# A change to a kernel

A Trainium2 kernel in raw Bass. Each change is traced through the code before it is run; then its result is given, and at the end why.

## The inputs

The reference program's inputs, by name, type and shape:

~~~text
x: float32 [16, 512, 128]
adj: float32 [512, 512]
L0_gnn_alpha_train: float32 [512]
L0_gnn_w: float32 [128, 128]
L0_gnn_d: float32 [128]
L0_gnn_fc_in_w: float32 [128, 128]
L0_gnn_fc_in_b: float32 [128]
L1_gnn_W1: float32 [128, 128]
L1_gnn_b1: float32 [128]
L1_gnn_W2: float32 [128, 128]
L1_gnn_b2: float32 [128]
~~~

## The kernel

This version passes the check below. Parts that the changes do not touch are left out, as marked.

~~~python
import math
import numpy as np
import concourse.bass as bass
from concourse import mybir
from contextlib import ExitStack
F32 = mybir.dt.float32
ALU = mybir.AluOpType
ACT = mybir.ActivationFunctionType
AX = mybir.AxisListType
P = 128
N = 512
T = N // P
D = 128
B = 16
C = B * D
# ... lines 16 to 22 stand in the diff
EPS = 2.0 ** -24
LN_EPS = 1e-5
TINY = 1e-34
BIG = 1024.0
# ... lines 27 to 36 left out
INV = 7
def shape_constants():
# ... lines 39 to 42 left out
    sib = np.zeros((P, INV, P))
# ... lines 44 to 46 left out
    return {
        "c_ident": np.concatenate([np.eye(P), np.eye(P)[:, :1]], 1),
        "c_before": (c < k).reshape(P, T * N),
        "c_notafter": (BIG * (c <= k)).reshape(P, T * N),
# ... lines 51 to 58 stand in the diff
    }
class Chain:
    def __init__(self, eng, sem):
        self.eng, self.sem, self.n = eng, sem, 0
# ... lines 63 to 65 left out
    def post(self, ins):
        ins.then_inc(self.sem, 1)
        self.n += 1
    def sync(self):
        self.eng.wait_ge(self.sem, self.n)
# ... lines 71 to 73 left out
    def wait(self, number):
        self.eng.wait_ge(self.sem, number)
    def restart(self):
        self.sync()
        self.eng.sem_clear(self.sem)
        self.n = 0
# ... lines 80 to 82 left out
def wide(ap, n):
    return ap.unsqueeze(2).broadcast_to([ap.shape[0], ap.shape[1], n])
def eig_gnn(nc, x, adj, alpha, w, d, fcw, fcb, W1, b1, W2, b2, consts, out, stop=99):
    ctx = ExitStack()
    with ctx:
        def sb(name, shape):
            return ctx.enter_context(nc.sbuf_tensor(name, shape, F32))
        def sem(name):
            return ctx.enter_context(nc.semaphore(name))
        ps = [ctx.enter_context(nc.psum_tensor(f"ps{i}", [P, N], F32)) for i in range(8)]
        ident = sb("ident", [P, P + 1])
# ... lines 94 to 101 stand in the diff
        before = sb("before", [P, T, N])
        notafter = sb("notafter", [P, T, N])
        ones = sb("ones", [P, P])
# ... lines 105 to 123 left out
        AsT = sb("AsT", [P, T, N])
        UR = sb("UR", [P, 2 * T * N])
        U = UR[:, 0:T * N].rearrange("p (t n) -> p t n", t=T)
        m3 = UR[:, T * N:2 * T * N].rearrange("p (t n) -> p t n", t=T)
        pairs = UR[:, :].rearrange("p (t n s) -> p t n s", t=T, s=2)
# ... lines 129 to 135 stand in the diff
        small = sb("small", [P, 64])
        eye = sb("eye", [P, 2, N // 2])
        Vt = sb("Vt", [P, T, N])
        lam = sb("lam", [P, T])
        junk = sb("junk", [P, N])
# ... lines 141 to 146 left out
        masks_loaded = sem("masks_loaded")
# ... lines 148 to 167 left out
        unit_cleared = sem("unit_cleared")
# ... lines 169 to 183 left out
        s_ready = sem("s_ready")
        panel_ready = sem("panel_ready")
# ... lines 186 to 192 stand in the diff
        tridiagonal_ready = sem("tridiagonal_ready")
        pool_chain = sem("pool_chain")
        vt_zeroed = sem("vt_zeroed")
        merge_chain = sem("merge_chain")
# ... lines 197 to 214 left out
        x_normalised = sem("x_normalised")
        iota_loaded = sem("iota_loaded")
        gram_ready = sem("gram_ready")
        triangles_ready = sem("triangles_ready")
# ... lines 219 to 252 left out
        permutation_ready = sem("permutation_ready")
        sorted_rows_ready = sem("sorted_rows_ready")
# ... lines 255 to 268 left out
        new_vectors_stored = sem("new_vectors_stored")
        BF16 = mybir.dt.bfloat16
        lanes = sb("lanes", [P, 48, T])
        split = ctx.enter_context(nc.sbuf_tensor("split", [P, 4, 2 * T], BF16))
        blocks = sb("blocks", [P, 6, T])
# ... lines 274 to 277 left out
        flat_of = lambda m: m.rearrange("p t n -> p (t n)")
        spare = h[:, 1, T * N // 2:T * N]
        place = 0
        sel, low, nac = [], [], []
        for kind in (sel, low, nac):
# ... lines 283 to 296 stand in the diff
        GROUPS = B // 4
        lnu = AsT[:, 0, 0:6 * GROUPS * T * 4].rearrange("p (q u b) -> p q u b", q=6, b=4)
# ... lines 299 to 304 left out
        couplings4 = base4[:, len(LEVELS):2 * len(LEVELS), :]
        by_group = lambda v: v.rearrange("p (a b) -> p a b", a=T)
        reflectors_t = AsT
        WN, WNt, WB, WBt = (by_group(AsT[:, i, :]) for i in range(T))
        WX, WXt = by_group(leafsel[:, :]), by_group(eye[:, :, :].rearrange("p a b -> p (a b)"))
# ... lines 310 to 321 left out
        NOTE = small[:, 23:24]
# ... lines 323 to 327 left out
        scratch = [junk[:, :], eye[:, :, :].rearrange("p a b -> p (a b)"), leafsel[:, :], iota[:, :]]
# ... lines 329 to 379 left out
        Mrow, AH = before, notafter
# ... lines 381 to 391 left out
        def _(sp):
            sp.dma_start(m1[:, :, :], adj.rearrange("(j p) n -> p j n", p=P)).then_inc(adj_loaded, 16)
            sp.dma_start(ident[:, :], consts["c_ident"]).then_inc(tables_loaded, 16)
            sp.dma_start(lower[:, :], consts["c_lower"]).then_inc(tables_loaded, 16)
            sp.dma_start(al4[:, :], alpha.rearrange("(j p) -> p j", p=P), allow_slow_non_contiguous=True).then_inc(alpha_loaded, 16)
            for dst, src in ((dcol, d), (b1col, b1), (fcbcol, fcb)):
                sp.dma_start(dst[:, :], src.rearrange("(p o) -> p o", o=1)).then_inc(weights_loaded, 16)
            sp.dma_start(b2_r[:, :], b2.partition_broadcast(P)).then_inc(weights_loaded, 16)
            for dst, src in ((wmat, w), (fcw_s, fcw), (W1s, W1), (W2s, W2)):
                sp.dma_start(dst[:, :], src).then_inc(weights_loaded, 16)
# ... lines 402 to 404 left out
            for dst, name in ((base4[:, :, :], "c_base"), (own[:, :, :], "c_own")):
                sp.dma_start(dst, consts[name].rearrange("p (a b) -> p a b", a=dst.shape[1])).then_inc(masks_loaded, 16)
            sp.dma_start(upper[:, :], consts["c_upper"]).then_inc(masks_loaded, 16)
# ... lines 408 to 418 stand in the diff
                sp.wait_ge(result_ready, 4 * (u + 1))
                sp.dma_start(out[4 * grp:4 * grp + 4, m * P:(m + 1) * P, :].rearrange("b p d -> p b d"),
                             xs[:, m, cols].rearrange("p (b d) -> p b d", b=4)).then_inc(result_written, 16)
            sp.wait_ge(result_written, 16 * GROUPS * T)
        @block.tensor
        def _(pe):
# ... lines 425 to 586 left out
            for k in range(N - 1):
# ... lines 588 to 668 left out
                if n_on > 1:
                    pe.wait_ge(y_ready, k + 1)
                    nc.tensor.matmul(ps[3][:, 8:10], ones[:, :], CY, start=True, stop=True).then_inc(cy_ready, 1)
# ... lines 672 to 677 left out
                    next(state, None)
# ... lines 679 to 700 stand in the diff
                        pe.wait_ge(wbw_stored, s)
# ... lines 702 to 739 left out
            def coupling_rows(li):
                b = LEVELS[li]
                pe.wait_ge(couplings_z_ready, li + 1)
                if b < P:
                    nw = T * b
# ... lines 745 to 747 left out
                else:
                    spread(ps[0], lam)
                    spread(ps[1], lanes[:, 0, :]).then_inc(z_rows_ready, 1)
            products = reflector_products()
            for li, b in enumerate(LEVELS):
                final = b == N
                packed = b < P
# ... lines 755 to 770 stand in the diff
                            last = nc.tensor.matmul(ps[0][:, win], split[:, 3, j:j + 1].broadcast_to([P, P]), perm16[:, j, win],
                                                    start=(j == js[0]), stop=(j == js[-1]))
                    last.then_inc(sorted_rows_ready, 1)
                    for half in range(2):
                        for w0, wl, js in windows(b):
                            win = slice(w0, w0 + wl)
                            for part in range(NPART):
                                for j in js:
                                    last = nc.tensor.matmul(
                                        ps[2 + half][:, win],
                                        split[:, part, half * T + j:half * T + j + 1].broadcast_to([P, P]),
# ... lines 782 to 792 stand in the diff
                    js = range(win.start // P, win.stop // P)
# ... lines 794 to 815 left out
                if not final:
# ... lines 817 to 819 left out
                    else:
                        for w0, wl, js in windows(b):
                            win = slice(w0, w0 + wl)
                            for r in js:
# ... lines 824 to 829 stand in the diff
                            if stored:
# ... lines 831 to 852 left out
            def back(u):
# ... lines 854 to 858 left out
                for j in range(T):
# ... lines 860 to 866 stand in the diff
                    if n >= 2:
# ... lines 868 to 898 left out
        def _(pool):
# ... lines 900 to 940 left out
            for k in range(N - 1):
# ... lines 942 to 946 left out
                ts(GT, XN, 0.0, None, ALU.is_gt).then_inc(signs_ready, 1)
                if k < N - 2:
# ... lines 949 to 953 left out
                    tt(BETAQ, erow[:, k:k + 1], RQ, ALU.mult).then_inc(bq_ready, 1)
# ... lines 955 to 957 left out
                if k % PANEL == PANEL - 1:
                    z.restart()
# ... lines 960 to 974 stand in the diff
                    pool.wait_ge(bw_ready, s)
                z.post(tt(WB, WN, couple, ALU.mult))
                tt(WBt, WNt, couple, ALU.mult).then_inc(couplings_ready, 1)
# ... lines 978 to 985 left out
        def _(act):
            act.wait_ge(alpha_loaded, 16)
            nc.scalar.activation(c4[:, 13, :], al4[:, :], ACT.Exp, scale=-1.0).then_inc(gate_exp_ready, 1)
            act.wait_ge(degrees_ready, 1)
            nc.scalar.activation(c4[:, 9, :], c4[:, 8, :], ACT.Sqrt).then_inc(degree_roots_ready, 1)
# ... lines 991 to 1101 left out
            for k in range(N - 1):
# ... lines 1103 to 1127 left out
                if not final:
# ... lines 1129 to 1151 left out
                    nc.scalar.activation(pairs[:, tp, k, 0:1], ident[:, pp:pp + 1], ACT.Identity, scale=U1,
                                         bias=pairs[:, tp, k, 0:1]).then_inc(u_ready, 1)
# ... lines 1154 to 1158 left out
                if stage:
                    kb, step, index, t0, n0 = stage
# ... lines 1161 to 1167 left out
                pass
            if stop <= 2:
# ... lines 1170 to 1175 stand in the diff
                    nc.scalar.activation(WX1, ps[5][:, :], ACT.Copy, scale=-1.0)
                    nc.scalar.activation(WX2, ps[6][:, :], ACT.Copy, scale=-1.0).then_inc(bw_stored, 1)
# ... lines 1178 to 1182 left out
                for grp in range(T):
# ... lines 1184 to 1188 left out
                    nc.scalar.activation(WX2, ps[6][:, :], ACT.Copy, scale=-1.0).then_inc(wuv_stored, 1)
                    yield
                    act.wait_ge(uwuv_ready, grp + 1)
                    for j in range(grp, T):
# ... lines 1193 to 1198 stand in the diff
                used = slice(1, min(T * b, N) + 1)
                nc.scalar.activation(rows[9][:, used], rows[4][:, used], ACT.Sqrt).then_inc(z_roots_ready, 1)
# ... lines 1201 to 1205 left out
                for n in range(NEWTON + 1):
                    act.wait_ge(discriminant_ready, li * (NEWTON + 1) + n + 1)
# ... lines 1208 to 1213 stand in the diff
                for i in range(T):
                    win = window(b, i)
# ... lines 1216 to 1223 stand in the diff
                last.then_inc(new_vectors_stored, 1)
            if stop <= 4:
                return
            def unit_squares(u):
                grp, m, cols = back_unit(u)
                act.wait_ge(means_ready, u + 1)
                for i in range(4):
                    mine = slice(m * C + grp * N + i * D, m * C + grp * N + (i + 1) * D)
                    nc.scalar.activation(m1w[:, m * N + i * D:m * N + (i + 1) * D], hT[:, mine], ACT.Square, bias=lnu[:, 1, u, i:i + 1],
                                         accum_out=lnu[:, 2, u, i:i + 1]).then_inc(unit_squares_ready, 1)
            def unit_deviation(u):
                act.wait_ge(unit_variances_ready, u + 1)
                nc.scalar.activation(lnu[:, 4, u, :], lnu[:, 3, u, :], ACT.Sqrt).then_inc(unit_deviations_ready, 1)
# ... lines 1237 to 1255 left out
        def _(dve):
# ... lines 1257 to 1467 left out
            nc.vector.memset(small[:, 61:62], LN_EPS).then_inc(eps_ready, 1)
            for k in range(N - 1):
# ... lines 1470 to 1479 left out
                    ts(na4, a4, -1.0, None, ALU.mult).then_inc(gate_ready, 1)
                householder(k)
# ... lines 1482 to 1507 stand in the diff
                g(nc.vector.tensor_reduce(dst, scratch, AX.X, ALU.add))
            def own_value(dst, src):
                for j in range(T):
# ... lines 1511 to 1566 stand in the diff
                    nw, z4 = T * b, L(0)
                    lanes_of = lambda i: own_rhs[:, i * nw:(i + 1) * nw].rearrange("p (t c) -> p t c", t=T)
                    table = sel[li].unsqueeze(1).broadcast_to([P, T, b])
# ... lines 1570 to 1580 stand in the diff
            for li, b in enumerate(LEVELS):
                packed = b < P
                nw = T * b if packed else N
# ... lines 1584 to 1588 left out
                blk = lambda i: blocks[:, i, 0:nb]
                each = lambda r: r.rearrange("p (q t) -> p q t", t=b)
# ... lines 1591 to 1599 stand in the diff
                if packed:
                    cuts = ae2[:, cut].rearrange("p (t q) -> p t q", t=T)
# ... lines 1602 to 1634 left out
                else:
                    dve.wait_ge(late_tables_loaded, 16 * 2)
                    for j in range(T):
                        win = window(b, j)
                        g.post(ts(m2w[:, j, win], keyr[:, win], key4[:, j:j + 1], None, ALU.is_lt, ALU.add,
                                  accum_out=r1[:, j:j + 1]))
# ... lines 1641 to 1646 left out
                    for j in range(T):
# ... lines 1648 to 1677 stand in the diff
                g(tt(z2, zs, zs, ALU.mult))
                g(ts(z2, z2, TINY, None, ALU.max))
                zd = row(3)
                dve.wait_ge(sorted_rows_ready, 3 * li + 3)
# ... lines 1682 to 1729 left out
                if packed:
                    most, basis = slice(0, nw - 1), inv[:, 1, 0:nw]
                    g.post(tt(junk[:, 0:nw], ps[4][:, 0:nw], cc, ALU.mult))
                    g(tt(prod[:, most], ps[4][:, 1:nw], after_of(8)[:, most], ALU.mult))
# ... lines 1734 to 1740 stand in the diff
                        win = window(b, r)
                        most = slice(win.start, win.stop - 1)
# ... lines 1743 to 1747 left out
                nc.vector.tensor_copy(NOTE, ones[:, 0:1]).then_inc(basis_ready, 1)
# ... lines 1749 to 1910 left out
                for n in range(NEWTON):
                    secular(t4, gR, gL, True)
                    g(tt(q16, hi, lo, ALU.subtract))
                    g.post(stt(out=neg, in0=q16, scalar=SAFE, in1=neg, op0=ALU.mult, op1=ALU.mult))
# ... lines 1915 to 1920 stand in the diff
                g(tt(x1, t4, act4, ALU.mult))
# ... lines 1922 to 1924 left out
                vectors = weighted[0] if packed else None
# ... lines 1926 to 1936 left out
                ts(L(29), sum1, TINY, None, ALU.max).then_inc(square_lengths_ready, 1)
# ... lines 1938 to 1944 left out
                else:
                    for j in range(T):
                        win = window(b, j)
                        mine = slice(j * P, (j + 1) * P)
# ... lines 1949 to 1951 left out
                if b < N:
# ... lines 1953 to 1956 left out
                    else:
                        for j in range(T):
                            win = window(b, j)
                            g.post(stt(out=m2w[:, j, win], in0=m1[:, j, win], scalar=1.0, in1=ps[2][:, win],
                                       op0=ALU.mult, op1=ALU.mult, accum_out=z4[:, j:j + 1]))
# ... lines 1962 to 1968 stand in the diff
            def back_sums(u):
                grp, m, cols = back_unit(u)
                dve.wait_ge(back_ready, u + 1)
                for i in range(4):
                    mine = slice(grp * N + i * D, grp * N + (i + 1) * D)
                    stt(out=hT[:, m * C + mine.start:m * C + mine.stop], in0=ps[6 + u % 2][:, i * D:(i + 1) * D], scalar=1.0,
                        in1=xs[:, m, mine], op0=ALU.mult, op1=ALU.add, accum_out=lnu[:, 0, u, i:i + 1]).then_inc(back_stored, 1)
# ... lines 1976 to 1980 left out
            dve.wait_ge(x_normalised, T * B)
# ... lines 1982 to 2018 left out
def kernel(**inputs):
# ... lines 2020 to 2022 left out
    arrays, args, consts = {}, [], {}
    for name in _INS:
        a = np.ascontiguousarray(inputs[name])
        arrays[f"in_{name}"] = a
        args.append(nc.dram_tensor(f"in_{name}", a.shape, mybir.dt.from_np(a.dtype), kind="ExternalInput").ap())
# ... lines 2028 to 2030 left out
        consts[name] = nc.dram_tensor(name, a.shape, F32, kind="ExternalInput").ap()
# ... lines 2032 to 2035 left out
~~~

## The check

Each version is built for the chip and then run in the instruction-level simulator with its race detector on. The run must end, and the outputs must be finite and agree with the reference within bounds. A version can fail by a data race, a semaphore race, a deadlock, NaN or inf, wrong values, a read of memory that it has not written, or a refusal by the build. The simulator fills memory that was never written with NaN and refuses most reads of bytes that still belong to an earlier tile.

## Change 1, to the kernel above

~~~diff
--- before.py
+++ after.py
@@ -16,7 +16,7 @@
 STEPS = 8
 BINOMIAL = [[math.comb(n, i) for i in range(STEPS + 1)] for n in range(STEPS + 1)]
 DT = 1.0 / STEPS
-LEVELS = [2, 4, 8, 16, 32, 64, 128, 256, 512]
+LEVELS = [4, 8, 16, 32, 64, 128, 256, 512]
 PACKED = [b for b in LEVELS if b < P]
 PRODUCTS_FROM = 32
 NORMS_FROM = 292
@@ -51,8 +51,12 @@
         "c_iota": np.broadcast_to(np.arange(N)[None], (P, N)),
         "c_base": np.stack([(k[:, :, 0] // b) * b for b in LEVELS] +
                            [0.5 ** 0.5 * (k[:, :, 0] % b == b // 2 - 1) for b in LEVELS] +
-                           [0.5 ** 0.5 * (k[:, :, 0] % b == b // 2) for b in LEVELS], 1).reshape(P, 3 * len(LEVELS) * T),
-        "c_own": np.stack([(p[:, None] // b == q[None] // b) for b in PACKED], 1).reshape(P, len(PACKED) * P),
+                           [0.5 ** 0.5 * (k[:, :, 0] % b == b // 2) for b in LEVELS] +
+                           [k[:, :, 0] % 2 == 0], 1).reshape(P, (3 * len(LEVELS) + 1) * T),
+        "c_own": np.stack([(p[:, None] // b == q[None] // b) for b in PACKED + [2]], 1).reshape(P, (len(PACKED) + 1) * P),
+        "c_lanes": np.concatenate([p[:, None] % b == np.arange(b)[None] for b in PACKED] +
+                                  [np.arange(b)[None] < p[:, None] % b for b in PACKED] +
+                                  [BIG * (np.arange(b)[None] <= p[:, None] % b) for b in PACKED], 1),
         "c_sib": sib.reshape(P, INV * P),
         "c_upper": (q[None] > p[:, None]),
         "c_lower": (q[None] < p[:, None]),
@@ -94,8 +98,8 @@
         iota = sb("iota", [P, N])
         G = sb("G", [P, STEPS, P])
         leafsel = sb("leafsel", [P, N])
-        base4 = sb("base4", [P, 3 * len(LEVELS), T])
-        own = sb("own", [P, len(PACKED), P])
+        base4 = sb("base4", [P, 3 * len(LEVELS) + 1, T])
+        own = sb("own", [P, len(PACKED) + 1, P])
         sib = sb("sib", [P, INV, P])
         upper = sb("upper", [P, P])
         lower = sb("lower", [P, P])
@@ -129,7 +133,6 @@
         flat = UR[:, :].rearrange("p (t m) -> p t m", t=T)
         m1 = sb("m1", [P, T, N])
         m2 = sb("m2", [P, T, N])
-        drow = sb("drow", [P, N])
         erow = sb("erow", [P, N + 2])
         am = sb("am", [P, N + 8])
         qrow = sb("qrow", [P, N])
@@ -186,7 +189,18 @@
         panel_copied = sem("panel_copied")
         panel_added = sem("panel_added")
         diagonal_ready = sem("diagonal_ready")
-        diagonal_row_ready = sem("diagonal_row_ready")
+        pair_columns_ready = sem("pair_columns_ready")
+        pairs_swapped = sem("pairs_swapped")
+        pair_squares_ready = sem("pair_squares_ready")
+        pair_roots_ready = sem("pair_roots_ready")
+        pair_tangents_ready = sem("pair_tangents_ready")
+        pair_secants_ready = sem("pair_secants_ready")
+        pair_vectors_ready = sem("pair_vectors_ready")
+        scales_ready = sem("scales_ready")
+        scales_spread = sem("scales_spread")
+        lane_tables_loaded = sem("lane_tables_loaded")
+        gram_stored = sem("gram_stored")
+        gram_diagonal_ready = sem("gram_diagonal_ready")
         vectors_taken = sem("vectors_taken")
         vectors_packed = sem("vectors_packed")
         householder_chain = sem("householder_chain")
@@ -283,14 +297,10 @@
             for b in PACKED:
                 kind.append(spare[:, place:place + b])
                 place += b
-        own16 = [spare[:, place + li * P // 2:place + (li + 1) * P // 2].bitcast(BF16) for li in range(len(PACKED))]
-        place += len(PACKED) * P // 2
+        lane_tables = spare[:, 0:place]
         coupled_basis = spare[:, place:place + T * PACKED[-1]]
-        own_rhs = h[:, 3, 2 * N:2 * N + 2 * T * PACKED[-1]]
-        parts16 = h[:, 1, 0:T * N // 2].bitcast(BF16)
+        own_rhs = h[:, 3, 2 * N:2 * N + 3 * T * PACKED[-1]]
         m2w = h[:, 3, :].rearrange("p (t n) -> p t n", t=T)
-        U_row = h[:, 2, N:2 * N]
-        own_m = h[:, 2, 2 * N:2 * N + 3 * P].rearrange("p (a b) -> p a b", a=3)
         NPART = 3
         m1w = m1[:, :, :].rearrange("p t n -> p (t n)")
         lnr = hT[:, 4 * N:4 * N + 6 * T * B].rearrange("p (q i) -> p q i", q=6)
@@ -408,11 +418,14 @@
             sp.wait_ge(euler_stored, EULER_GROUPS)
             sp.dma_start(sib[:, :, :], consts["c_sib"].rearrange("p (a b) -> p a b", a=INV)).then_inc(masks_loaded, 16)
             sp.wait_ge(tridiagonal_ready, 1)
+            sp.wait_ge(x_normalised, T * B)
+            sp.dma_start(lane_tables, consts["c_lanes"]).then_inc(lane_tables_loaded, 16)
             sp.dma_start(iota[:, :], consts["c_iota"]).then_inc(iota_loaded, 16)
+            sp.wait_ge(diagonal_ready, 1)
             for dst, name in ((before[:, :, :], "c_before"), (notafter[:, :, :], "c_notafter")):
                 sp.dma_start(dst, consts[name].rearrange("p (a b) -> p a b", a=T)).then_inc(late_tables_loaded, 16)
             if stop <= 4:
-                sp.wait_ge(new_vectors_stored, len(LEVELS))
+                sp.wait_ge(new_vectors_stored, len(LEVELS) + 1)
                 return
             for u in range(GROUPS * T):
                 grp, m, cols = back_unit(u)
@@ -679,22 +692,25 @@
                 keep_clock(halves_of[k][2])
             for _ in state:
                 pass
-            pe.wait_ge(diagonal_ready, 1)
-            nc.tensor.matmul(ps[0][:, 0:1], ident[:, 0:1].broadcast_to([P, P]), small[:, 40:41], start=True, stop=True)
-            for j in range(T):
-                at = slice(max(j * P, 1), (j + 1) * P)
-                last = nc.tensor.matmul(ps[0][:, at], ones[:, :], junk[:, at], start=True, stop=True)
-            last.then_inc(diagonal_row_ready, 1)
             if stop <= 2:
                 return
-            pe.wait_ge(vectors_packed, 1)
-            for grp in range(T):
-                for j in range(T):
-                    last = nc.tensor.matmul(ps[7][:, grp * P:(grp + 1) * P], U[:, j, grp * P:(grp + 1) * P],
-                                            U[:, j, grp * P:(grp + 1) * P], start=(j == 0), stop=(j == T - 1))
-            last.then_inc(gram_ready, 1)
+            pe.wait_ge(masks_loaded, 16 * 4)
+            pe.wait_ge(pair_columns_ready, 1)
+            nc.tensor.matmul(ps[3][:, 0:T], sib[:, 0, :], lam[:, :], start=True, stop=True)
+            nc.tensor.matmul(ps[3][:, T:2 * T], sib[:, 0, :], couplings4[:, 0, :], start=True, stop=True).then_inc(pairs_swapped, 1)
+            pe.wait_ge(scales_ready, 1)
+            nc.tensor.matmul(ps[2][:, 0:P], small[:, 21:22].broadcast_to([P, P]), ident[:, 0:P],
+                             start=True, stop=True).then_inc(scales_spread, 1)
+            def reflector_gram():
+                pe.wait_ge(vectors_packed, T)
+                for grp in range(T):
+                    for j in range(T):
+                        last = nc.tensor.matmul(ps[7][:, grp * P:(grp + 1) * P], U[:, j, grp * P:(grp + 1) * P],
+                                                U[:, j, grp * P:(grp + 1) * P], start=(j == 0), stop=(j == T - 1))
+                last.then_inc(gram_ready, 1)
             def reflector_products():
                 one = ident[:, 0:P]
+                pe.wait_ge(triangles_ready, 2 * T)
                 for s in range(INV):
                     pe.wait_ge(couplings_ready, s + 1)
                     if s:
@@ -755,16 +771,13 @@
                 nw = T * b if packed else N
                 if li == 0:
                     coupling_rows(0)
-                pe.wait_ge(permutation_ready, li + 1)
                 if packed:
-                    part = lambda i: parts16[:, i * nw:(i + 1) * nw]
-                    nc.tensor.matmul(ps[0][:, 0:nw], own16[li], part(6), start=True, stop=True).then_inc(sorted_rows_ready, 1)
-                    for half in range(2):
-                        for i in range(NPART):
-                            last = nc.tensor.matmul(ps[2 + half][:, 0:nw], own16[li], part(half * NPART + i),
-                                                    start=(i == 0), stop=(i == NPART - 1))
-                        last.then_inc(sorted_rows_ready, 1)
+                    for i, bank in enumerate((ps[0], ps[2], ps[3])):
+                        pe.wait_ge(permutation_ready, 3 * li + i + 1)
+                        nc.tensor.matmul(bank[:, 0:nw], own[:, li, :], own_rhs[:, i * nw:(i + 1) * nw],
+                                         start=True, stop=True).then_inc(sorted_rows_ready, 1)
                 else:
+                    pe.wait_ge(permutation_ready, 3 * (li + 1))
                     for w0, wl, js in windows(b):
                         win = slice(w0, w0 + wl)
                         for j in js:
@@ -782,11 +795,10 @@
                                         perm16[:, j, win], start=(part == 0 and j == js[0]),
                                         stop=(part == NPART - 1 and j == js[-1]))
                         last.then_inc(sorted_rows_ready, 1)
-                if li:
-                    pe.wait_ge(new_vectors_stored, li)
+                pe.wait_ge(new_vectors_stored, li + 1)
                 for r in range(T):
                     if packed:
-                        last = nc.tensor.matmul(ps[4][:, r * b:(r + 1) * b], Vt[:, r, r * P:(r + 1) * P] if li else ident[:, 0:P],
+                        last = nc.tensor.matmul(ps[4][:, r * b:(r + 1) * b], Vt[:, r, r * P:(r + 1) * P],
                                                 flat_of(m1[:, :, :])[:, r * b:(r + 1) * b], start=True, stop=True)
                         continue
                     win = window(b, r)
@@ -824,6 +836,8 @@
                                 last = nc.tensor.matmul(ps[2][:, win], couplings4[:, li + 1, r:r + 1].broadcast_to([P, P]), m2[:, r, win],
                                                         start=(r == js[0]), stop=(r == js[-1]))
                     last.then_inc(coupled_rows_ready, 1)
+                    if li == 0:
+                        reflector_gram()
                     if b >= PRODUCTS_FROM:
                         for _ in range(NEWTON + 1):
                             stored = next(products, None)
@@ -860,7 +874,7 @@
                     last = nc.tensor.matmul(ps[6 + u % 2][:, :], A[:, j, m * P:(m + 1) * P], h[:, j, cols],
                                             start=(j == 0), stop=(j == T - 1))
                 last.then_inc(back_ready, 1)
-            pe.wait_ge(new_vectors_stored, len(LEVELS))
+            pe.wait_ge(new_vectors_stored, len(LEVELS) + 1)
             pe.wait_ge(x_normalised, T * B)
             for n in range(B + 2):
                 if n < B:
@@ -960,15 +974,12 @@
             z.restart()
             if stop <= 2:
                 return
-            pool.wait_ge(tridiagonal_ready, 1)
-            pool.wait_ge(unit_cleared, 1)
-            z(nc.gpsimd.tensor_copy(Vt[:, :, :], pairs[:, :, :, 0]))
-            z.restart()
-            z(nc.gpsimd.tensor_copy(U, Vt[:, :, :]))
-            nc.gpsimd.memset(small[:, 60:61], 0.0).then_inc(vectors_packed, 1)
-            z.restart()
-            nc.gpsimd.memset(Vt[:, :, :], 0.0).then_inc(vt_zeroed, 1)
-            pool.wait_ge(triangles_ready, 1)
+            four = lambda m: m.unsqueeze(1).broadcast_to([P, T, P])
+            pool.wait_ge(masks_loaded, 16 * 4)
+            pool.wait_ge(gram_stored, 1)
+            z.post(tt(WN, WB, four(upper[:, :]), ALU.mult))
+            z(tt(WNt, WB, four(lower[:, :]), ALU.mult))
+            pool.wait_ge(gram_diagonal_ready, 1)
             for s in range(INV):
                 couple = sib[:, s:s + 1, :].broadcast_to([P, T, P])
                 if s:
@@ -1170,6 +1181,7 @@
                 return
             for _ in norms:
                 pass
+            L = lambda i: lanes[:, i, :]
             def reflector_copies():
                 for s in range(INV):
                     act.wait_ge(bw_ready, s + 1)
@@ -1193,6 +1205,27 @@
                         last = nc.scalar.activation(reflectors_t[:, j, :], ps[4 + j][:, :], ACT.Copy)
                     last.then_inc(reflected, 1)
                     yield
+            act.wait_ge(tridiagonal_ready, 1)
+            act.wait_ge(unit_cleared, 1)
+            for j in range(T):
+                nc.scalar.activation(Vt[:, j, :], pairs[:, j, :, 0], ACT.Copy).then_inc(vectors_taken, 1)
+            act.wait_ge(vectors_taken, T)
+            act.wait_ge(diagonal_ready, 1)
+            for j in range(T):
+                nc.scalar.activation(U[:, j, :], Vt[:, j, :], ACT.Copy).then_inc(vectors_packed, 1)
+            act.wait_ge(pair_squares_ready, 1)
+            nc.scalar.activation(L(43), L(42), ACT.Sqrt).then_inc(pair_roots_ready, 1)
+            act.wait_ge(pair_tangents_ready, 1)
+            nc.scalar.activation(L(43), L(42), ACT.Sqrt, bias=ones[:, 0:1]).then_inc(pair_secants_ready, 1)
+            act.wait_ge(vectors_packed, T)
+            for j in range(T):
+                nc.scalar.activation(Vt[:, j, :].rearrange("p (a b) -> p a b", a=T),
+                                     ones[:, :].unsqueeze(1).broadcast_to([P, T, P]), ACT.Copy, scale=0.0).then_inc(vt_zeroed, 1)
+            act.wait_ge(vt_zeroed, T)
+            act.wait_ge(pair_vectors_ready, 1)
+            for j in range(T):
+                last = nc.scalar.activation(Vt[:, j, j * P:(j + 1) * P], flat_of(m2[:, :, :])[:, j * P:(j + 1) * P], ACT.Copy)
+            last.then_inc(new_vectors_stored, 1)
             copies = reflector_copies()
             for li, b in enumerate(LEVELS):
                 act.wait_ge(z_squares_ready, li + 1)
@@ -1208,6 +1241,17 @@
                     nc.scalar.activation(lanes[:, 43, :], lanes[:, 42, :], ACT.Sqrt).then_inc(discriminant_root_ready, 1)
                     if PRODUCTS_FROM <= b < N:
                         next(copies, None)
+                    if li == 0 and n == 2:
+                        act.wait_ge(gram_ready, 1)
+                        nc.scalar.activation(AsT[:, 2, :], ps[7][:, :],
+                                             ACT.Copy).then_inc(gram_stored, 1)
+                    if li == 1 and n == 0:
+                        act.wait_ge(gram_diagonal_ready, 1)
+                        for grp in range(T):
+                            nc.scalar.activation(WX[:, grp, :], ident[:, 0:P], ACT.Copy,
+                                                 scale=blocks[:, 5, grp:grp + 1]).then_inc(triangles_ready, 1)
+                            nc.scalar.activation(WXt[:, grp, :], ident[:, 0:P], ACT.Copy,
+                                                 scale=blocks[:, 5, grp:grp + 1]).then_inc(triangles_ready, 1)
                 act.wait_ge(square_lengths_ready, li + 1)
                 nc.scalar.activation(lanes[:, 30, :], lanes[:, 29, :], ACT.Sqrt).then_inc(lengths_ready, 1)
                 act.wait_ge(coefficients_transposed, li + 1)
@@ -1216,8 +1260,6 @@
                     last = nc.scalar.activation(A[:, i, win], ps[4 + i][:, win], ACT.Copy)
                 last.then_inc(coefficients_t_stored, 1)
                 act.wait_ge(new_vectors_ready, li + 1)
-                if li == 0:
-                    act.wait_ge(vt_zeroed, 1)
                 for j in range(T):
                     win = window(b, j)
                     last = nc.scalar.activation(Vt[:, j, win], ps[4 + j][:, win], ACT.Copy)
@@ -1482,26 +1524,45 @@
                 if k % PANEL == PANEL - 1:
                     h_.restart()
             next_reflected(N - 2)
-            h_.post(nc.vector.memset(erow[:, N - 1:N + 2], 0.0))
+            L = lambda i: lanes[:, i, :]
+            nc.vector.memset(erow[:, N - 1:N + 2], 0.0).then_inc(tridiagonal_ready, 1)
+            if stop <= 2:
+                return
+            d4, e4, ep4 = L(2), L(3), L(4)
+            spans = []
             for j in range(T):
                 first = max(j * P, 1)
                 at, diagonal = slice(first - 1, (j + 1) * P - 1), junk[:, first:(j + 1) * P]
-                h_(stt(out=diagonal, in0=pairs[:, j, at, 0], scalar=2.0, in1=pairs[:, j, at, 1], op0=ALU.mult, op1=ALU.mult))
-                h_(tt(diagonal, diagonal, AH[:, j, at], ALU.add))
-                h_.post(tt(diagonal, diagonal, ident[:, first - j * P:P], ALU.mult))
+                spans.append((at, diagonal, ident[:, first - j * P:P]))
+                h_.post(stt(out=diagonal, in0=pairs[:, j, at, 0], scalar=2.0, in1=pairs[:, j, at, 1], op0=ALU.mult, op1=ALU.mult))
+            has_products = h_.n
+            dve.wait_ge(tridiagonal_ready, 1)
+            for j in range(T):
+                mine = slice(j * P, (j + 1) * P)
+                h_.post(stt(out=scratch[2][:, mine], in0=erow[:, mine], scalar=1.0, in1=ident[:, 0:P],
+                            op0=ALU.mult, op1=ALU.mult, accum_out=e4[:, j:j + 1]))
+            h_.wait(has_products)
+            for j in range(T):
+                at, diagonal, own_place = spans[j]
+                h_.post(tt(diagonal, diagonal, AH[:, j, at], ALU.add))
+            has_diagonals = h_.n
+            for j in range(T):
+                at, diagonal, own_place = spans[j]
+                h_.post(stt(out=scratch[1][:, max(j * P, 1):(j + 1) * P], in0=erow[:, at], scalar=1.0, in1=own_place,
+                            op0=ALU.mult, op1=ALU.mult, accum_out=ep4[:, j:j + 1]))
+            h_.wait(has_diagonals)
+            for j in range(T):
+                at, diagonal, own_place = spans[j]
+                h_.post(stt(out=diagonal, in0=diagonal, scalar=1.0, in1=own_place, op0=ALU.mult, op1=ALU.mult,
+                            accum_out=d4[:, j:j + 1]))
             h_.sync()
-            nc.vector.tensor_copy(NOTE, ones[:, 0:1]).then_inc(diagonal_ready, 1)
-            dve.wait_ge(diagonal_row_ready, 1)
-            h_(nc.vector.tensor_copy(drow[:, :], ps[0][:, :]))
-            nc.vector.tensor_copy(NOTE, ones[:, 0:1]).then_inc(tridiagonal_ready, 1)
-            if stop <= 2:
-                return
+            stt(out=d4[:, 0:1], in0=ident[:, 0:1], scalar=small[:, 40:41], in1=d4[:, 0:1],
+                op0=ALU.mult, op1=ALU.add).then_inc(diagonal_ready, 1)
             def magnitude(out, x):
                 return nc.vector.scalar_tensor_tensor(out=out, in0=x, scalar=-1.0, in1=x, op0=ALU.mult, op1=ALU.max)
             g = Chain(dve, merge_chain)
             dve.wait_ge(x_normalised, T * B)
             dve.wait_ge(masks_loaded, 16 * 4)
-            L = lambda i: lanes[:, i, :]
             U32 = mybir.dt.uint32
             def taken_of(dst, rows_, table, scratch):
                 g(tt(scratch, rows_, table, ALU.mult))
@@ -1511,56 +1572,72 @@
                     g.post(stt(out=junk[:, j * P:(j + 1) * P], in0=src[:, j * P:(j + 1) * P], scalar=1.0,
                                in1=ident[:, 0:P], op0=ALU.mult, op1=ALU.mult, accum_out=dst[:, j:j + 1]))
                 g.sync()
-            sg, ae2, u = qrow, am[:, 0:N], U_row
+            ae2 = am[:, 0:N]
             ORG = small[:, 20:21]
-            g.post(ts(sg[:, :], erow[:, 0:N], 0.0, 2.0, ALU.is_ge, ALU.mult))
-            g(magnitude(ae2, erow[:, 0:N]))
-            g.post(nc.vector.tensor_reduce(small[:, 21:22], ae2, AX.X, ALU.max))
-            g.post(ts(junk[:, :], drow[:, :], 1.0, None, ALU.add))
-            g(ts(sg[:, :], sg[:, :], -1.0, None, ALU.add))
-            g.post(nc.vector.tensor_reduce(small[:, 22:23], junk[:, :], AX.X, ALU.max, apply_absolute_value=True))
-            dleaf = drow[:, :]
-            g(tt(dleaf[:, 0:N - 1], dleaf[:, 0:N - 1], ae2[:, 0:N - 1], ALU.subtract))
-            g(tt(dleaf[:, 1:N], dleaf[:, 1:N], ae2[:, 0:N - 1], ALU.subtract))
-            own_value(lam, dleaf)
-            g.post(ts(ae2, ae2, 2.0, None, ALU.mult))
-            g.post(nc.vector.memset(u[:, 0:1], 0.0))
-            g.post(tt(ORG, small[:, 21:22], small[:, 22:23], ALU.max))
-            g(nc.vector.tensor_copy(u[:, 1:N], sg[:, 0:N - 1]))
-            own_value(L(0), u)
-            signs4 = L(0).unsqueeze(1).broadcast_to([P, len(LEVELS), T])
-            g(tt(base4[:, 2 * len(LEVELS):, :], base4[:, 2 * len(LEVELS):, :], signs4, ALU.mult))
-            g(tt(couplings4, couplings4, base4[:, 2 * len(LEVELS):, :], ALU.add))
+            even4 = base4[:, 3 * len(LEVELS), :]
+            sided = base4[:, 2 * len(LEVELS):3 * len(LEVELS), :]
+            el4, er4, eu4, sg4, ab4, sq4, dl4, ad4, f4, rs4, tan4, et4, zt4 = (L(i) for i in range(5, 18))
+            g.post(magnitude(el4, e4))
+            g.post(magnitude(er4, ep4))
+            g.post(tt(eu4, e4, ep4, ALU.subtract))
+            g.post(ts(sg4, ep4, 0.0, 2.0, ALU.is_ge, ALU.mult))
+            g.sync()
+            dve.wait_ge(diagonal_ready, 1)
+            g(tt(lam[:, :], d4, el4, ALU.subtract))
+            g.post(tt(eu4, eu4, even4, ALU.mult))
+            g.post(ts(sg4, sg4, -1.0, None, ALU.add))
+            g(tt(lam[:, :], lam[:, :], er4, ALU.subtract))
+            g.post(tt(eu4, eu4, ep4, ALU.add))
+            g(tt(sided, sided, sg4.unsqueeze(1).broadcast_to([P, len(LEVELS), T]), ALU.mult))
+            tt(couplings4, couplings4, sided, ALU.add).then_inc(pair_columns_ready, 1)
+            g.post(magnitude(ab4, eu4))
+            g.post(stt(out=sq4, in0=eu4, scalar=4.0, in1=eu4, op0=ALU.mult, op1=ALU.mult))
+            g(ts(d4, d4, 1.0, None, ALU.add))
+            nc.vector.tensor_reduce(small[:, 21:22], lanes[:, 2:4, :].rearrange("p a t -> p (a t)"), AX.X, ALU.max,
+                                    apply_absolute_value=True).then_inc(scales_ready, 1)
+            dve.wait_ge(pairs_swapped, 1)
+            g(tt(dl4, ps[3][:, 0:T], lam[:, :], ALU.subtract))
+            g(tt(ad4, dl4, dl4, ALU.mult))
+            tt(L(42), ad4, sq4, ALU.add).then_inc(pair_squares_ready, 1)
+            g(stt(out=f4, in0=dl4, scalar=0.0, in1=even4, op0=ALU.is_equal, op1=ALU.mult))
+            g.post(magnitude(ad4, dl4))
+            g(stt(out=f4, in0=dl4, scalar=0.0, in1=f4, op0=ALU.is_gt, op1=ALU.add))
+            g.post(tt(lam[:, :], lam[:, :], ab4, ALU.add))
+            g(ts(f4, f4, 2.0, -1.0, ALU.mult, ALU.add))
+            g(stt(out=f4, in0=f4, scalar=2.0, in1=eu4, op0=ALU.mult, op1=ALU.mult))
+            dve.wait_ge(pair_roots_ready, 1)
+            g(tt(rs4, L(43), ad4, ALU.add))
+            g(ts(rs4, rs4, TINY, None, ALU.max))
+            g(nc.vector.reciprocal(rs4, rs4))
+            g(tt(tan4, f4, rs4, ALU.mult))
+            g(ts(tan4, tan4, -1.0, 1.0, ALU.max, ALU.min))
+            tt(L(42), tan4, tan4, ALU.mult).then_inc(pair_tangents_ready, 1)
+            pair_vectors = lanes[:, 18:20, :].rearrange("p a t -> p (a t)").rearrange("p (t c) -> p t c", c=2)
+            g.post(tt(et4, eu4, tan4, ALU.mult))
+            g.post(tt(zt4, ps[3][:, T:2 * T], tan4, ALU.mult))
+            g(stt(out=rs4, in0=tan4, scalar=1.0, in1=even4, op0=ALU.add, op1=ALU.mult))
+            g.post(tt(lam[:, :], lam[:, :], et4, ALU.subtract))
+            g.post(tt(zt4, couplings4[:, 0, :], zt4, ALU.subtract))
+            g.post(tt(pair_vectors[:, :, 0], rs4, tan4, ALU.subtract))
+            g.post(ts(pair_vectors[:, :, 1], rs4, -1.0, 1.0, ALU.mult, ALU.add))
+            dve.wait_ge(pair_secants_ready, 1)
+            g(nc.vector.reciprocal(ad4, L(43)))
+            g(tt(L(0), zt4, ad4, ALU.mult))
+            g.post(tt(pair_vectors, pair_vectors, wide(ad4, 2), ALU.mult))
             edges = hT[:, 0:15 * 540].rearrange("p (i x) -> p i x", x=540)
             g.post(nc.vector.memset(edges[:, :, 0:1], 0.0))
-            for li, b in enumerate(PACKED):
-                blocks_last = lambda m: m.rearrange("p (q c) -> p c q", c=b)
-                g.post(nc.vector.tensor_reduce(sel[li], blocks_last(ident[:, 0:P]), AX.X, ALU.add))
-                g.post(nc.vector.tensor_copy(own16[li], own[:, li, :]))
-                g(tt(junk[:, 0:P], lower[:, :], own[:, li, :], ALU.mult))
-                g(nc.vector.tensor_reduce(low[li], blocks_last(junk[:, 0:P]), AX.X, ALU.add))
-                g(tt(nac[li], low[li], sel[li], ALU.add))
-                g(ts(nac[li], nac[li], BIG, None, ALU.mult))
-            def triangles_begun():
-                dve.wait_ge(gram_ready, 1)
+            def gram_diagonal():
+                dve.wait_ge(gram_stored, 1)
                 for grp in range(T):
-                    g.post(stt(out=junk[:, grp * P:(grp + 1) * P], in0=ps[7][:, grp * P:(grp + 1) * P], scalar=1.0, in1=ident[:, 0:P],
+                    g.post(stt(out=junk[:, grp * P:(grp + 1) * P], in0=WB[:, grp, :], scalar=1.0, in1=ident[:, 0:P],
                                op0=ALU.mult, op1=ALU.mult, accum_out=dg4[:, grp:grp + 1]))
-                g.post(tt(WN, gram, four(upper[:, :]), ALU.mult))
-                g(tt(WNt, gram, four(lower[:, :]), ALU.mult))
-            def triangles_finished():
+                g.sync()
                 g(ts(iv4, dg4, 0.0, None, ALU.is_equal))
                 g(stt(out=iv4, in0=dg4, scalar=0.5, in1=iv4, op0=ALU.mult, op1=ALU.add))
-                g(nc.vector.reciprocal(iv4, iv4))
-                for grp in range(T):
-                    g.post(ts(WX[:, grp, :], ident[:, 0:P], iv4[:, grp:grp + 1], None, ALU.mult))
-                    g.post(ts(WXt[:, grp, :], ident[:, 0:P], iv4[:, grp:grp + 1], None, ALU.mult))
-                g.sync()
-                nc.vector.tensor_copy(small[:, 63:64], ones[:, 0:1]).then_inc(triangles_ready, 1)
-            four = lambda m: m.unsqueeze(1).broadcast_to([P, T, P])
-            gram = ps[7][:, :].rearrange("p (a b) -> p a b", a=T)
-            dg4, iv4 = L(46), L(47)
+                nc.vector.reciprocal(iv4, iv4).then_inc(gram_diagonal_ready, 1)
+            dg4, iv4 = blocks[:, 4, :], blocks[:, 5, :]
             dve.wait_ge(iota_loaded, 16)
+            dve.wait_ge(lane_tables_loaded, 16)
             def couplings_out(li):
                 b = LEVELS[li]
                 if b < P:
@@ -1570,11 +1647,10 @@
                     g.post(tt(lanes_of(0), table, wide(lam[:, :], b), ALU.mult))
                     g(tt(lanes_of(1), table, wide(z4, b), ALU.mult))
                 nc.vector.tensor_copy(small[:, 62:63], ones[:, 0:1]).then_inc(couplings_z_ready, 1)
-            def spread_out(matrix, lanes_in):
+            def spread_out(matrix, lanes_in, li):
                 b = lanes_in.shape[2]
                 shape = [P, T, P // b, b]
-                li = LEVELS.index(b)
-                g(tt(matrix[:, 0:T * P].rearrange("p (t q c) -> p t q c", t=T, c=b), lanes_in.unsqueeze(2).broadcast_to(shape),
+                return (tt(matrix[:, 0:T * P].rearrange("p (t q c) -> p t q c", t=T, c=b), lanes_in.unsqueeze(2).broadcast_to(shape),
                      own[:, li, :].rearrange("p (q c) -> p q c", c=b).unsqueeze(1).broadcast_to(shape), ALU.mult))
             CHANGED = small[:, 28:29]
             changed = dve.alloc_register("changed")
@@ -1591,9 +1667,12 @@
                 in_lanes = lambda table: table.unsqueeze(1).broadcast_to([P, T, b])
                 z4 = L(0)
                 if li == 0:
-                    g(nc.vector.tensor_copy(z4, couplings4[:, 0, :]))
                     couplings_out(0)
-                    triangles_begun()
+                    spread_out(flat_of(m2[:, :, :]), pair_vectors, len(PACKED)).then_inc(pair_vectors_ready, 1)
+                    g(magnitude(ae2, erow[:, 0:N]))
+                    g(ts(ae2, ae2, 2.0, None, ALU.mult))
+                    dve.wait_ge(scales_spread, 1)
+                    g.post(nc.vector.tensor_reduce(ORG, ps[2][:, 0:P], AX.X, ALU.max))
                 g(nc.vector.memset(edges[:, :, nw + 1:nw + 2], 0.0))
                 g.post(nc.vector.memset(rows[7][:, nw + 1:nw + 2], 1.0))
                 rho4 = L(11)
@@ -1648,30 +1727,28 @@
                         win = window(b, j)
                         g.post(ts(m1[:, j, win], iota[:, win], pos4[:, j:j + 1], None, ALU.is_equal))
                         g.post(ts(perm16[:, j, win], iota[:, win], pos4[:, j:j + 1], None, ALU.is_equal))
-                zl, rest = lanes[:, 5:7, :].rearrange("p a t -> p (a t)"), lanes[:, 7:9, :].rearrange("p a t -> p (a t)")
-                g.post(nc.vector.tensor_copy(L(5), z4))
-                g(nc.vector.tensor_copy(L(6), lam[:, :]))
-                g(nc.vector.tensor_copy(split[:, 0, :], zl))
-                g(tt(rest, zl, split[:, 0, :], ALU.subtract))
-                g(nc.vector.tensor_copy(split[:, 1, :], rest))
-                g(tt(rest, rest, split[:, 1, :], ALU.subtract))
-                g.post(nc.vector.tensor_copy(split[:, 2, :], rest))
-                g(ts(split[:, 3, 0:T], key4, BIG / 2, None, ALU.is_ge))
                 if packed:
-                    for half in range(2):
-                        three = [P, NPART, T, b]
-                        g.post(tt(parts16[:, half * NPART * nw:(half + 1) * NPART * nw].rearrange("p (i t c) -> p i t c", i=NPART, t=T),
-                                  perm.unsqueeze(1).broadcast_to(three),
-                                  split[:, 0:NPART, half * T:(half + 1) * T].unsqueeze(3).broadcast_to(three), ALU.mult))
-                    g(tt(each(parts16[:, 2 * NPART * nw:(2 * NPART + 1) * nw]), perm, wide(split[:, 3, 0:T], b), ALU.mult))
-                nc.vector.tensor_copy(NOTE, ones[:, 0:1]).then_inc(permutation_ready, 1)
-                if li == 0:
-                    triangles_finished()
+                    part = lambda i: each(own_rhs[:, i * nw:(i + 1) * nw])
+                    g(ts(L(7), key4, BIG / 2, None, ALU.is_ge))
+                    tt(part(0), perm, wide(L(7), b), ALU.mult).then_inc(permutation_ready, 1)
+                    tt(part(1), perm, wide(z4, b), ALU.mult).then_inc(permutation_ready, 1)
+                    tt(part(2), perm, wide(lam[:, :], b), ALU.mult).then_inc(permutation_ready, 1)
+                else:
+                    zl, rest = lanes[:, 5:7, :].rearrange("p a t -> p (a t)"), lanes[:, 7:9, :].rearrange("p a t -> p (a t)")
+                    g.post(nc.vector.tensor_copy(L(5), z4))
+                    g(nc.vector.tensor_copy(L(6), lam[:, :]))
+                    g(nc.vector.tensor_copy(split[:, 0, :], zl))
+                    g(tt(rest, zl, split[:, 0, :], ALU.subtract))
+                    g(nc.vector.tensor_copy(split[:, 1, :], rest))
+                    g(tt(rest, rest, split[:, 1, :], ALU.subtract))
+                    g.post(nc.vector.tensor_copy(split[:, 2, :], rest))
+                    g(ts(split[:, 3, 0:T], key4, BIG / 2, None, ALU.is_ge))
+                    nc.vector.tensor_copy(NOTE, ones[:, 0:1]).then_inc(permutation_ready, 3)
                 dve.wait_ge(sorted_rows_ready, 3 * li + 1)
                 zs, ds, z2, zz, w, fl, cc, pv, tau = (row(i) for i in (0, 1, 2, 4, 5, 6, 7, 8, 9))
                 t1, t2, dp, rz, kp = (row(i) for i in (10, 11, 12, 13, 14))
-                g(ts(kp, ps[0][:, 0:nw], 0.5, None, ALU.is_lt))
-                g(nc.vector.tensor_copy(pv, kp))
+                g.post(ts(kp, ps[0][:, 0:nw], 0.5, None, ALU.is_lt))
+                g(ts(pv, ps[0][:, 0:nw], 0.5, None, ALU.is_lt))
                 g(nc.vector.memset(pv[:, 0::b], 0.0))
                 dve.wait_ge(sorted_rows_ready, 3 * li + 2)
                 g(nc.vector.tensor_copy(zs, ps[2][:, 0:nw]))
@@ -1734,7 +1811,7 @@
                     g(nc.vector.tensor_tensor_scan(scan[:, 0:nw], nss, junk[:, 0:nw], 0.0, ALU.mult, ALU.add))
                     g(tt(basis, scan[:, 0:nw], after_of(7), ALU.mult))
                     g(tt(basis[:, most], basis[:, most], prod[:, most], ALU.subtract))
-                    spread_out(flat_of(m2[:, :, :]), each(basis))
+                    g(spread_out(flat_of(m2[:, :, :]), each(basis), li))
                     g(tt(each(coupled_basis[:, 0:nw]), each(basis), wide(couplings4[:, li + 1, :], b), ALU.mult))
                 else:
                     for r in range(T):
@@ -1915,6 +1992,8 @@
                     g(stt(out=npos, in0=q16, scalar=SAFE, in1=npos, op0=ALU.mult, op1=ALU.mult))
                     g.post(tt(cut_h, hi, neg, ALU.subtract))
                     g.post(tt(cut_l, lo, npos, ALU.add))
+                    if li == 0 and n == 3:
+                        gram_diagonal()
                     moved(t4, roots_so_far + n + 2)
                     g(tt(x1, x1, cut_h, ALU.min))
                     g(tt(t4, x1, cut_l, ALU.max))
@@ -1962,7 +2041,7 @@
                         g.sync()
                     couplings_out(li + 1)
                 if packed:
-                    spread_out(flat_of(m1[:, :, :]), vectors)
+                    g(spread_out(flat_of(m1[:, :, :]), vectors, li))
                 nc.vector.tensor_copy(NOTE, ones[:, 0:1]).then_inc(coefficients_ready, 1)
             if stop <= 4:
                 return
~~~

### Trace

1. The hunks, in order.
   - LEVELS drops 2, leaving 8 levels; PACKED becomes [4, 8, 16, 32, 64].
   - c_base gains an even-row plane, c_own keeps its b=2 plane, now at the end, and c_lanes is new.
   - drow, own16, parts16, U_row and own_m go. Twelve semaphores are added and one is removed.
   - lane_tables and a wider own_rhs are views of h.
   - SP loads c_lanes after x_normalised, and the late tables after diagonal_ready.
   - PE swaps pairs into ps[3], spreads scales into ps[2], runs the Gram into ps[7] later, and sorts rows with fp32 own into ps[0], ps[2], ps[3].
   - Pool builds WN and WNt from WB.
   - ACT takes over the Vt/U copies, the zeroing, the pair roots, the Gram evacuation and WX/WXt.
   - DVE forms the diagonal in columns, solves the 2x2 leaves, and moves the Gram diagonal to n == 3 of level 0.

2. Shapes. The widths of PACKED sum to 124, so `place` is 372 after sel, low and nac. c_lanes concatenates three groups over PACKED: also 372, in the same order. coupled_basis takes 256 more: 628 of 1024. own_rhs is 1024 + 768 = 1792 of 2048. base4 is 3*8+1 = 25 planes on both sides, and own is 5+1 = 6. SBUF shrinks by drow.

3. Are the table values the old ones? Old sel[p,c] was 1 at c = p % b. Old low summed lower*own, which is c < p % b. Old nac was BIG*(low+sel), which is c <= p % b. All agree.

4. Diagonal. For j=0, first=1, at=0:127 and own_place=ident[:,1:128]. Partition p gets entry p-1, and partition 0 gets zero. `stt(out=d4[:, 0:1], in0=ident[:, 0:1], scalar=small[:, 40:41]...` adds row 0's head value. For j=1, at=127:255 with ident[:,0:128]. ep4 follows the same slices, so ep4[k]=erow[k-1]. erow's tail is zeroed, and `dve.wait_ge(tridiagonal_ready, 1)` precedes its read. has_products and has_diagonals cover the junk read-after-writes, and h_.sync covers d4.

5. tridiagonal_ready now fires before pairs and AH are read. Can someone overwrite them? SP writes notafter (= AH) only after `sp.wait_ge(diagonal_ready, 1)`. ACT only reads pairs before its own `act.wait_ge(diagonal_ready, 1)`, and writes U after it. iota has lost its former use by then, since the new scratch writes are indices 1 and 2, not 3. The early signal is covered.

6. Leaf arithmetic. lam has both neighbours' |e| subtracted. eu4 is e4 on even rows and ep4 on odd rows, so adding ab4 restores the in-pair tear. dl4 is partner minus own. The sign factor is +1 on the larger-partner side, and a tie gives even +1, odd -1, so tan is antisymmetric. `lam - et4` gives a-te on even rows and c+te on odd rows. For an even row, rs4=1+t gives vector (1,-t); for an odd row, rs4=0 gives (-tan,1)=(t,1). PE uses Vt[:, r, ...] as lhsT, so partition means eigenvector, which matches. z is coupling minus partner coupling times tan, over the secant: the same rotation. sib[:,0,:]'s content is left out; as the first sibling mask it must link p to its pair partner.

7. DVE chain at the leaf. eu4 and sg4 are posted, and the next g() syncs them before use. couplings4 is written outside g, but pair_columns_ready → PE → pairs_swapped orders it before zt4 is formed. PE reads lam in the first swap matmul; lam changes only after pairs_swapped. L(42) is rewritten after pair_roots_ready, and L(43) after rs4 was synced. ad4 and tan4 are each synced before their readers. NaN from 0/0 is shut out by `ts(rs4, rs4, TINY, None, ALU.max)`.

8. Scales. `ts(d4, d4, 1.0...)` is synced, then lanes 2:4 are reduced with absolute value. The matmul with small[:,21:22] as broadcast lhsT against ident puts partition n's maximum in column n. ORG is the maximum over 128 columns. DVE reads ps[2] before issuing any permutation, and PE's next ps[2] write waits on permutation_ready 2.

9. Is there a cycle? ACT needs diagonal, squares and tangents from DVE, then vt_zeroed from itself, then pair_vectors_ready. DVE reaches pair_vectors_ready after iota and lane_tables (SP waits x_normalised, which DVE also waits on) and couplings_out(0). scales_spread is waited on later, and PE issues it before coupling_rows(0). PE then needs new_vectors_stored 1, given by ACT after pair_vectors_ready. No cycle.

10. m2 and Vt. m2's pair blocks are read by ACT before new_vectors_stored 1. The seen rewrite of m2 at level 0 follows DVE's read of ps[4], which PE wrote after that wait. For li=0, 3 and 7, PE waits 1, 4 and 8, and ACT has posted 1+li. The end wait is 9 = len+1.

11. UR hazard. DVE no longer waits on the Gram early, so could it write UR while ACT still copies? DVE passed pair_roots_ready, whose ACT instruction follows all U copies in a strict FIFO queue. Closed there.

12. Sorted rows, li=0, nw=16. Parts sit at 0, 16 and 32 of own_rhs. permutation_ready is 1, 2, 3, and PE waits 1, 2, 3. For li=4 it waits 13, 14, 15 and parts end at 768. At li=5 DVE adds 3, giving 18 = 3*(5+1). DVE reads ps[0] while PE writes ps[2] and ps[3]: distinct banks. couplings_out(li+1) rewrites parts 0 and 1 after sorted_rows_ready 3li+3. The increment of 3 sits on an engine instruction; the Trainium skill's overview says compute semaphores step by 1, so a builder refusal is a residual risk.

13. Gram. PE writes ps[7] after the coupled rows of level 0. ACT at n=2 waits gram_ready and stores AsT[:,2] = WB. DVE at n=3 waits gram_stored. Through DVE this also orders PE's later ps[4..7] transposes after ACT's read. By n=3 DVE has needed only roots ACT posts before or after that copy, and PE does not wait on Newton before the Gram, so no cycle. It requires NEWTON > 3; that constant is left out.

14. Pool multiplies WB by upper and lower after gram_stored. It overwrites WB only after gram_diagonal_ready, when DVE's reads are synced, and z() completes WN and WNt. ACT writes WX and WXt at li=1, n=0 after gram_diagonal_ready, with 8 increments. PE waits 2*T=8 at the first products step, b=32, li=3.

15. dg4 and iv4 move to blocks rows 4 and 5. Does a blk(5) write fall between level 0 n=3 and level 1 n=0? Also, is junk live at n=3? Those uses are left out and stay unresolved.

16. Operands. Activation Copy takes [P,1] scales from SBUF and Sqrt a [P,1] bias: legal on ScalarE. Pool's operands are all SBUF. New DVE instructions read at most one PSUM tensor each.

17. Weighing. No printed line gives a failure. The riskiest new access is ACT's in-place takeover of UR and Vt, closed by diagonal_ready and pair_roots_ready. Remaining doubt lies in the blocks rows, junk, NEWTON and the increment of 3. The forecast is a pass.

Verdict before the run: it passes the check (chance of passing: 75 in 100).

### Result

The version passed the check. It also gave the right result on a Trainium2 chip.

## Why change 1 passed

A near version failed with a data race:

~~~text
RaceCondition: Single-core race (core 0)
READ(lanes) without proper synchronization with prior op WRITE(lanes) which is DVE instruction #13024, but this READ is only synchronized with DVE instructions through #13023.
Prior Instruction I-57516 : DVE TensorScalarPtr wait:S[masks_loaded]>=64 out=[dt.float32@lanes_set+20:[[192, 128], [1, 4]]] in=[dt.float32@lanes_set+12:[[192, 128], [1, 4]], -1, dt.float32@lanes_set+12:[[192, 128], [1, 4]]] op0=AluOpType.mult reverse0=False op1=AluOpType.max reverse1=False apply_transpose=False is_tensor_scalar_addr=False is_scalar_tensor_tensor=True is_tensor_tensor_scan=False negate_second_output=False  update:S[merge_chain]++1
[cut]
~~~

From that version to this one (the hunks that bear on the fault; 4 others are left out):

~~~diff
--- before.py
+++ after.py
@@ -1582,4 +1582,5 @@
             g.post(tt(eu4, e4, ep4, ALU.subtract))
             g.post(ts(sg4, ep4, 0.0, 2.0, ALU.is_ge, ALU.mult))
+            g.sync()
             dve.wait_ge(diagonal_ready, 1)
             g(tt(lam[:, :], d4, el4, ALU.subtract))
~~~

The weakest place is the opening of the leaf arithmetic. `g.post(magnitude(el4, e4))` writes lanes plane 5 and only posts. Three more posts follow, then `g(tt(lam[:, :], d4, el4, ALU.subtract))` reads that plane. `dve.wait_ge(diagonal_ready, 1)` covers d4 but is met by the earlier instruction that writes it. The line that closes the gap is `g.sync()` before that wait.

The near version lacked it. Its message names the write: out at lanes_set+20, in at lanes_set+12, four columns each, mult by -1 then max. With T = 4 these are planes 5 and 3, so el4 and e4. The reader is cut from the message. It is likely the lam subtraction, since "only synchronized with DVE instructions through #13023" fits the diagonal_ready instruction issued just before write #13024.

The deciding rule comes from the message: a same-engine read on DVE needs a wait or an explicit drain that covers the write. The VectorE skill page agrees that pipeline drain does not make such a read safe. It also measured that one intervening DVE op removed the staleness, and three stand here, so harm on a chip from the near version is unclear and not run.

The trace in hindsight. The forecast was right. Step 7 decided it, but only partly: "eu4 and sg4 are posted, and the next g() syncs them before use" leaves out el4, which that very g() reads, and the closing `g.sync()` is never quoted. Step 17 placed the risk at UR and Vt instead. Steps 6, 13 and 15 rested on left-out lines: sib plane 0, NEWTON, and the uses of blocks and junk. The pass settles these for the checker, and also that the build takes the increment of 3 in step 12. The correct chip result agrees with this but gives no ordering proof.

To carry over. When serial Vector steps are turned into posted ones, list every operand of the first instruction that reads, and find for each the wait that covers its last write; a wait on a semaphore raised by an earlier instruction covers none of the later posts.
